# A change to a kernel

A Trainium2 kernel in raw Bass. Each change is traced through the code before it is run; then its result is given, and at the end why.

## The inputs

From the reference program:

~~~python
kernel_name = 'mk_gnn_resnorm_d1_gnn_r8_579c97'
_drawn_inputs = setup_inputs
def setup_inputs(seed: int=0):
    np.random.seed(seed)
    _w = jnp.asarray
    def _rec_inputs():
        import jax
        import jax.numpy as jnp
        _gk = jax.random.key(seed)
        x = -0.0001006 + 1 * jax.random.normal(jax.random.fold_in(_gk, 1), (6250, 96), jnp.float32)
        _s = jax.random.randint(jax.random.fold_in(_gk, 2), (50000,), 0, 6250, jnp.int32)
        _d = jax.random.randint(jax.random.fold_in(_gk, 3), (50000,), 0, 6250, jnp.int32)
        _loop = jnp.arange(6250, dtype=jnp.int32)
        src = jnp.concatenate([_s, _d, _loop])
        dst = jnp.concatenate([_d, _s, _loop])
        _o = jnp.argsort(dst, stable=True)
        src = src[_o]
        dst = dst[_o]
        return (x, src, dst)
    x, src, dst = _rec_inputs()
    def _L0_gnn_setup():
        import jax, jax.numpy as jnp
        import numpy as np
        N_NODES = 6250
        N_EDGES = 100000
        D_MODEL = 96
        HEADS = 4
        key = jax.random.key(seed)
        ks = jax.random.split(key, 6)
        scale = 1.0 / np.sqrt(D_MODEL)
        return {'embeds': jax.random.normal(ks[0], (N_NODES, D_MODEL), dtype=jnp.float32), 'qW': jax.random.normal(ks[1], (D_MODEL, D_MODEL), dtype=jnp.float32) * scale, 'kW': jax.random.normal(ks[2], (D_MODEL, D_MODEL), dtype=jnp.float32) * scale, 'vW': jax.random.normal(ks[3], (D_MODEL, D_MODEL), dtype=jnp.float32) * scale, 'rows': jax.random.randint(ks[4], (N_EDGES,), 0, N_NODES, dtype=jnp.int32), 'cols': jax.random.randint(ks[5], (N_EDGES,), 0, N_NODES, dtype=jnp.int32)}
    _L0_gnn_all = _L0_gnn_setup()
    _L0_gnn_in = {k: v for k, v in _L0_gnn_all.items() if k in ('qW', 'kW', 'vW')}
    del _L0_gnn_all
    return {'x': x, 'src': src, 'dst': dst, 'L0_gnn_qW': _L0_gnn_in['qW'], 'L0_gnn_kW': _L0_gnn_in['kW'], 'L0_gnn_vW': _L0_gnn_in['vW']}
def setup_inputs(seed=0):
    import zlib
    import numpy as np
    out = dict(_drawn_inputs(seed))
    spreads = {}
    factors = {}
    for name, (base, spread) in spreads.items():
        noise = np.random.default_rng([zlib.crc32(name.encode()), seed]).standard_normal(out[name].shape)
        drawn = base * np.exp(spread * noise) if base else spread * noise
        out[name] = jnp.asarray(drawn.astype(out[name].dtype))
    for name, factor in factors.items():
        out[name] = (out[name] * factor).astype(out[name].dtype)
    return out
~~~

## The kernel

This version passes the check below. Parts that the changes do not touch are left out, as marked.

~~~python
import concourse.bass as bass
from concourse import mybir
from contextlib import ExitStack
def gnn(nc, x, src, dst, qW, kW, vW, out):
    f32, i32, u16 = mybir.dt.float32, mybir.dt.int32, mybir.dt.uint16
    f16, bf16 = mybir.dt.float16, mybir.dt.bfloat16
    ALU = mybir.AluOpType
    ACT = mybir.ActivationFunctionType
    AX = mybir.AxisListType
    P = 128
    N, D = x.shape
    E = src.shape[0]
    HEADS = 4
    DH = D // HEADS
    NB = (N + P - 1) // P
    LASTB = N - (NB - 1) * P
    EP, EC = 125, E // 125
    assert EP * EC == E
    RW = D + HEADS
    U = 5
    R = 8
    SU = 10
    KD = 4
    L = 2
    LS = (3, 4, 4, 4, 4)
    Y = 6
    GC = [140, 110, 130, 160, 160, 150]
    G = len(GC)
    assert sum(GC) == EC and all(c % SU == 0 for c in GC)
    PAD = NB * (P - 1)
    TS, GT, left = [], [], 0
    for g, c in enumerate(GC):
        held = EP * c + left
# ... lines 34 to 39 left out
    PAIRS = -(-NB // 2)
    assert PAIRS % U == 0
    MT = 2 * PAIRS
    GT.append(MT + alone)
    XC = PAD // P + U
    GW = [t + XC for t in GT[:-1]] + GT[-1:]
    NCH = -(-max(TS) // P)
    IW = P * NCH + 1
    assert XC <= min(GT) and max(GW) <= 3 * P and NCH <= 4
    H = SU
    GK = [c // H for c in GC]
    ROUNDS = [[(k, min(k + 10, K)) for k in range(0, K, 10)] for K in GK]
    TV0 = [sum(len(r) for r in ROUNDS[:g]) for g in range(G + 1)]
    KMAX = max(GK)
    C0 = [sum(GC[:g]) for g in range(G + 1)]
    V0 = [c // SU for c in C0]
    B0 = [sum(GT[:g]) // U for g in range(G + 1)]
    T0 = [b * U for b in B0]
    NT, NBT = T0[G], B0[G]
    NG = NBT - PAIRS // U
    MB = B0[G - 1]
    CMAX, TMAX = max(GC), max(TS)
    assert TMAX + 1 <= 512 and P * TMAX < 1 << 16 and IW >= max(GW)
    PC = 7
    NPC = NB // PC
    assert NPC * PC == NB
    PLAN = []
    def gathered(n):
        if not isinstance(n, int) or n >= MB + MT // U:
            return n - PAIRS // U
        return n if n < MB else MB + (n - MB) // 2
    def last_use(k):
        if k < MB:
            return k
        return MB + 2 * (k - MB) + 1 if k < MB + PAIRS // U else k + PAIRS // U
    def plan_iters(m, count, units=()):
        units = list(units) + [()] * (count - len(units))
        PLAN.append(("iters", m, 0, units))
        return m + count
    def plan_last(m):
        looped = max(m, MB + MT // U + 1)
        PLAN.append(("iters", m, 0, [()] * (looped - m)))
        reps = max(0, NBT - L - looped) // R
        PLAN.append(("loop", looped, reps))
        PLAN.append(("iters", looped + reps * R, 0, [()] * (NBT + 2 - looped - reps * R)))
    def shares(count, parts):
        return [count * k // parts for k in range(parts + 1)]
    def plan():
        def rank(g):
            return ([f"mark{i}" for i in range(4)] + [f"tally{r}" for r in range(len(ROUNDS[g]))]
                    + ["pair0", "pair1", "pair2", "pay", "count", "base0", "base1", "bounds"]
                    + [f"sel{i}" for i in range(7)] + ["table", "tree", "own"])
# ... lines 92 to 125 left out
    kv_dram = nc.dram_tensor("kv_table", [NB * P, 2 * D], f32).ap()
    with ExitStack() as ctx:
        def sb(name, shape, dt):
            return ctx.enter_context(nc.sbuf_tensor(name, shape, dt))
        def pb(name, shape, dt):
            return ctx.enter_context(nc.psum_tensor(name, shape, dt))
        def sem(name):
            return ctx.enter_context(nc.semaphore(name))
        iota_i = sb("iota_i", [P, IW], i32)
        iota_f = sb("iota_f", [P, IW], f32)
        iota_s = sb("iota_s", [P, P, SU], f16)
        pos_h = sb("pos_h", [EP, GC[0]], f16)
        iota_u = sb("iota_u", [P, NB], u16)
        part_i = sb("part_i", [P, 1], i32)
        part_f = sb("part_f", [P, 1], f32)
        ident_f = sb("ident_f", [P, P], f32)
        iota_t = sb("iota_t", [P, P, U], bf16)
        ident_bf = sb("ident_bf", [P, P], bf16)
        tri_h = sb("tri_h", [P, P], f16)
        ones_h = sb("ones_h", [P, P], f16)
        last_p = sb("last_p", [P, 1], f32)
        weigh_h = sb("weigh_h", [P, P], f16)
        rows_f = sb("rows_f", [P, 4], f32)
        times_f = sb("times_f", [P, 4], f32)
        plus_f = sb("plus_f", [P, 4], f32)
        ident_h = sb("ident_h", [P, P], f16)
        w_all = sb("w_all", [D, 3 * D], f32)
        xlast = sb("xlast", [P, D], f32)
        qt = sb("qt", [P, NB, D], f32)
        acc = sb("acc", [P, NB, RW], f32)
        src_i = sb("src_i", [EP, EC], i32)
        dst_i = sb("dst_i", [EP, EC], i32)
        tmp_i = sb("tmp_i", [EP, CMAX], i32)
        bin_u = sb("bin_u", [EP, CMAX], u16)
        pay_a = sb("pay_a", [EP, EC], f16)
        pay_b = sb("pay_b", [EP, EC], f16)
        pos_p = sb("pos_p", [EP, EC], f16)
        pos_t = sb("pos_t", [EP, EC], f32)
        rank_u = sb("rank_u", [EP, CMAX], u16)
        same_u = sb("same_u", [EP, CMAX], u16)
        steps_m = sb("steps_m", [P, max(NB * CMAX, 2 * NPC * PC * D)], f16)
        place_m = sb("place_m", [EP, max(14 * CMAX, 6 * P * SU)], u16)
        kst_m = sb("kst_m", [EP, NB * (KMAX + 2)], f16)
        kb_m = sb("kb_m", [EP, NB * (KMAX + 2)], u16)
        cnt_f = sb("cnt_f", [EP, NB], f32)
        cnt = sb("cnt", [EP, NB], f16)
        step_i = sb("step_i", [EP, NB], i32)
        step_lo = sb("step_lo", [EP, NB], i32)
        need_i = sb("need_i", [P, NB], i32)
        need = sb("need", [P, NB], f32)
        whole_i = sb("whole_i", [P, NB], i32)
        whole = sb("whole", [P, NB], f32)
        rest_i = sb("rest_i", [P, NB], i32)
        rest = sb("rest", [P, NB], f32)
        ends = sb("ends", [P, 4, NB], f32)
# ... lines 181 to 183 left out
        extra = sb("extra", [P, 1], f32)
        coef = sb("coef", [NB, 4], f16)
        after = sb("after", [NB, IW], f16)
        wafter = sb("wafter", [NB, max(GW)], f16)
        where = sb("where", [P, NCH], f32)
        whose = sb("whose", [P, NCH], f32)
        choice = sb("choice", [P, NCH, max(GW)], f16)
        broken = sb("broken", [P, NCH, NB], f16)
        goes_on = sb("goes_on", [NB, P * NCH], f16)
        dif = sb("dif", [P, 2, P * NCH], f16)
        turned = sb("turned", [P, 2, NCH, P], f16)
        part = sb("part", [NB, 2, P], f16)
        over = sb("over", [P, 2, XC], f16)
        over_b = sb("over_b", [1, XC], f16)
        firstp = sb("firstp", [P, NB], f32)
        endp = sb("endp", [P, NB], f32)
        LW = P * SU
        lhs_m = place_m[:, 0:6 * LW].bitcast(f16)
        lhs_1 = lhs_m[:, 0:2 * LW].rearrange("p (i q c) -> p i q c", i=2, c=SU)
        lhs_a = lhs_m[:, 2 * LW:4 * LW].rearrange("p (i q c) -> p i q c", i=2, c=SU)
        lhs_b = lhs_m[:, 4 * LW:6 * LW].rearrange("p (i q c) -> p i q c", i=2, c=SU)
        theta = steps_m[0:EP, 0:2 * SU * (TMAX + 1)].rearrange("p (i c t) -> p i c t", i=2, c=SU)
        cum_a = sb("cum_a", [P, max(TMAX + 1, max(GT))], f32)
        cum_b = sb("cum_b", [P, TMAX + 1], f32)
        bits_a = sb("bits_a", [P, max(GT)], i32)
        bits_b = sb("bits_b", [P, max(GT)], i32)
        spread_f = cum_a
        flip = sb("flip", [EP, CMAX], i32)
        dst_s = sb("dst_s", [P, NG * U], i32)
        loc_s = sb("loc_s", [P, NT], bf16)
        blk_s = sb("blk_s", [1, NT], i32)
        kv = sb("kv", [P, R, U, 2 * D], f32)
        ohb = sb("ohb", [P, 4, P, U], bf16)
        onehT = sb("onehT", [P, 2, U * P], f32)
        oneh = sb("oneh", [P, 2, U, P], f32)
        T1 = TS[0] + 1
        iota_d = oneh[:, :, :, :].rearrange("p i u n -> p (i u n)").bitcast(f16)[:, 0:T1 * KD]
        iota_d = iota_d.rearrange("p (t c) -> p t c", c=KD)
        theta_d = onehT[0:EP, :, :].rearrange("p i n -> p (i n)").bitcast(f16)[:, 0:2 * T1 * KD]
        theta_d = theta_d.rearrange("p (i t c) -> p i t c", i=2, c=KD)
        prod = sb("prod", [P, 2, U * D], f32)
# ... lines 225 to 229 left out
        both = sb("both", [P, NB], f32)
# ... lines 231 to 237 left out
        CH = PC * D
        stg = kv_m[:, 0:3 * 3 * CH].rearrange("p (i b d) -> p i b d", i=3, d=3 * D)
        xc = acc_m[:, 0:4 * CH].rearrange("p (i b d) -> p i b d", i=4, d=D)
        xT = [acc_m[0:D, 4 * CH + i * PC * P:4 * CH + (i + 1) * PC * P].rearrange("p (b n) -> p b n", n=P)
              for i in range(2)]
        def end_bufs(memory, first):
            return [memory[:, i * CH:(i + 1) * CH].rearrange("p (b d) -> p b d", d=D)
                    for i in range(first, first + NPC)]
        xe = end_bufs(steps_m[:, 0:2 * NPC * CH].bitcast(f32), 0)
        yout = end_bufs(kv_m, 0)
        PARTS = [(0, 1), (1, 3), (3, 5), (5, NPC)]
        HALF = 4
        ps_a = pb("ps_a", [P, 512], f32)
        ps_b = pb("ps_b", [P, 512], f32)
        ps_t = [pb(f"ps_t{i}", [P, 512], f32) for i in range(2)]
        ps_q = [pb(f"ps_q{i}", [P, 512], f32) for i in range(2)]
        ps_r = [pb(f"ps_r{i}", [P, 512], f32) for i in range(2)]
        ps_p = ps_r + ps_t
        ps_last = [ps_r[(NBT - 1) % R % 2]] + ps_q + ps_t
        s_x = [sem(f"s_x{i}") for i in range(4)]
        s_xe = [sem(f"s_xe{i}") for i in range(NPC)]
        s_two = sem("s_two")
        s_xl = sem("s_xl")
        s_w = sem("s_w")
        s_src = [sem("s_src0"), sem("s_src1")]
        s_dst = sem("s_dst")
# ... lines 264 to 285 left out
        s_lhs_a = sem("s_lhs_a")
        s_lhs = sem("s_lhs")
# ... lines 288 to 290 left out
        s_bin = sem("s_bin")
        s_dif = sem("s_dif")
# ... lines 293 to 298 left out
        s_cum = sem("s_cum")
# ... lines 300 to 325 left out
        def wait(eng, s, v):
            if not (isinstance(v, int) and v <= 0):
                eng.wait_ge(s, v)
        def follow(eng, tiles, unit, pieces):
            for what in PLAN:
# ... lines 331 to 335 left out
                elif what[0] == "iters":
                    _, m0, g, units = what
                    for k, vs in enumerate(units):
                        late = eng is nc.tensor
                        sorts = [(g, v - late, (v - late) % 2) for v in vs if V0[g] <= v - late < V0[g + 1]]
                        tiles(m0 + k, (m0 + k) % R, sorts if unit else ())
                elif what[2]:
                    _, m0, reps = what
# ... lines 344 to 346 left out
        def sort_stretch(eng, unit, g, v0, v1):
            if not unit:
                return
            a = min(v1, v0 + 2)
            b = a + max(0, v1 - 1 - a) // 2 * 2
            for v in range(v0, a):
                unit(g, v, v % 2)
            if b > a:
                with eng.Fori(a, b - 1, 2) as i:
                    for k in range(2):
                        unit(g, i + k, (a + k) % 2)
            for v in range(b, v1):
                unit(g, v, v % 2)
        def there(n):
            return not isinstance(n, int) or 0 <= n < NBT
        def blocks_of(engine, n):
            return nc.values_load_multi_w_load_instructions(
                blk_s[0:1, bass.ds(n * U, U)], engines=[engine], min_val=0, max_val=NB - 1,
                skip_runtime_bounds_check_because="clamped when the table is made")[1]
        block = ctx.enter_context(nc.Block())
        @block.sync
        def _(sp):
            def load_x(i, to, slot_sem):
                n = PC if i < NPC - 1 else PC - 1
                sp.dma_start(to[:, 0:n, :],
                             x[i * PC * P:(i * PC + n) * P, :].rearrange("(b p) d -> p b d", p=P)).then_inc(slot_sem, 16)
            src_rows = src.rearrange("(p c) -> p c", c=EC)
            sp.dma_start(src_i[:, 0:GC[0]], src_rows[:, 0:GC[0]]).then_inc(s_src[0], 16)
            load_x(0, xc[:, 0], s_x[0])
            for i, w in enumerate((qW, kW, vW)):
                sp.dma_start(w_all[:, i * D:(i + 1) * D], w).then_inc(s_w, 16)
            load_x(1, xc[:, 1], s_x[1])
            sp.dma_start(dst_i[:, :], dst.rearrange("(p c) -> p c", c=EC)).then_inc(s_dst, 16)
            for i in (2, 3):
                load_x(i, xc[:, i], s_x[i])
            sp.wait_ge(s_xpad, 1)
            sp.dma_start(xlast[0:LASTB, :], x[(NB - 1) * P:N, :]).then_inc(s_xl, 16)
            sp.dma_start(src_i[:, GC[0]:EC], src_rows[:, GC[0]:EC]).then_inc(s_src[1], 16)
            kv_rows = kv_dram.rearrange("(i b p) d -> i p b d", p=P, b=PC)
            for i in range(NPC):
# ... lines 387 to 390 left out
                sp.dma_start(kv_rows[i], stg[:, i % 3, :, D:3 * D]).then_inc(s_kvst[i % 3], 16)
            sp.wait_ge(s_bin, V0[G])
            for i in range(NPC):
                load_x(i, xe[i], s_xe[i])
# ... lines 395 to 406 left out
        def _(pool):
# ... lines 408 to 416 left out
            def copy_q(i):
                pool.wait_ge(s_prjc, PC * (i + 1))
                nc.gpsimd.tensor_copy(qt[:, i * PC:(i + 1) * PC, :], stg[:, i % 3, :, 0:D]).then_inc(s_qi, 1)
# ... lines 420 to 426 left out
            for g in range(G):
                pool.wait_ge(s_sorted, g + 1)
                for n in range(B0[g], B0[g + 1] if g < G - 1 else NG):
# ... lines 430 to 435 left out
                    for u in range(U):
# ... lines 437 to 439 left out
                        ).then_inc(s_kv[nm], 16)
            pool.wait_ge(s_bin, V0[G])
            for i in range(NPC):
                pool.wait_ge(s_den, 1 if i == 0 else 2)
                wait(pool, s_two, i)
                y = acc[:, i * PC:(i + 1) * PC, 0:D].rearrange("p b (h d) -> p b h d", h=HEADS)
                nc.gpsimd.tensor_tensor(y, y, den[:, i * PC:(i + 1) * PC, :].unsqueeze(3)
                                        .to_broadcast([P, PC, HEADS, DH]), ALU.mult).then_inc(s_div, 1)
        @block.tensor
        def _(pe):
            def transpose_x(i):
                pe.wait_ge(s_x[i % 4], 16 * (i // 4 + 1))
                if i == 0:
                    pe.wait_ge(s_const, 1)
                if i == NPC - 1:
                    pe.wait_ge(s_xl, 16)
                for h, (a, b) in enumerate(((0, 4), (4, PC))):
                    wait(pe, s_xtc, 2 * i + h - 1)
                    for j in range(a, b):
                        xb = xlast[:, :] if i * PC + j == NB - 1 else xc[:, i % 4, j, :]
                        last = nc.tensor.transpose(ps_q[h][0:D, (j - a) * P:(j - a + 1) * P], xb, ident_f[:, :])
                    last.then_inc(s_xt, 1)
            def project(i):
                for j in range(PC):
                    b = i * PC + j
                    if j == 0 or j == 4:
                        pe.wait_ge(s_xtc, 2 * i + 1 + (j == 4))
                    if j == 0 and i == 0:
                        pe.wait_ge(s_w, 48)
                    wait(pe, s_prjc, b - 3)
                    nc.tensor.matmul(ps_p[b % 4][:, 0:3 * D], xT[i % 2][:, j, :], w_all[:, :],
                                     start=True, stop=True).then_inc(s_prj, 1)
            def tally(g, r):
                C, K = GC[g], GK[g]
# ... lines 474 to 476 left out
                if r == 0:
                    pe.wait_ge(s_mark, g + 1)
                    wait(pe, s_sorted, g)
                if r >= 2:
                    pe.wait_ge(s_tev, TV0[g] + r - 1)
                for j in range(H):
                    last = nc.tensor.matmul(ps[0:EP, 0:NB * (b - a)], ident_h[0:EP, 0:EP],
                                            marks[:, :, j * K + a:j * K + b], start=j == 0, stop=j == H - 1)
                last.then_inc(s_tally, 1)
            def count(g):
                pe.wait_ge(s_cnt, g + 1)
                nc.tensor.matmul(ps_a[:, 0:NB], tri_h[0:EP, :], cnt[:, :], start=True, stop=True)
                nc.tensor.matmul(ps_a[:, 64:64 + NB], ones_h[0:EP, :], cnt[:, :],
                                 start=True, stop=True).then_inc(s_pre, 1)
            def table(g):
                w = GW[g] if g < G - 1 else alone
                pe.wait_ge(s_after, g + 1)
                nc.tensor.matmul(ps_a[:, 0:w], weigh_h[0:NB, :], wafter[:, 0:w], start=True, stop=g == 0)
                if g:
                    nc.tensor.matmul(ps_a[:, 0:XC], ones_h[0:1, :], over_b[0:1, :], start=False, stop=True)
                for k in range(NCH):
                    for i in range(2):
                        last = nc.tensor.matmul(ps_a[:, 480 + 2 * k:482 + 2 * k], after[:, k * P + i:(k + 1) * P + i],
                                                coef[:, 2 * i:2 * i + 2], start=i == 0, stop=i == 1)
                last.then_inc(s_tab, 1)
            def turn(g):
                if g:
                    pe.wait_ge(s_choose, g + 1)
                    pe.wait_ge(s_part, g)
                for i, ps in enumerate((ps_a, ps_b)):
                    pe.wait_ge(s_dif, 2 * g + i + 1)
                    for k in range(NCH):
                        to = ps[:, k * P:(k + 1) * P]
                        last = nc.tensor.matmul(to, dif[:, i, k * P:(k + 1) * P], ident_h[:, :],
                                                start=True, stop=g == 0)
                        if g:
                            last = nc.tensor.matmul(to, goes_on[:, k * P:(k + 1) * P], part[:, i, :],
                                                    start=False, stop=True)
                    last.then_inc(s_turn, 1)
            def pick(g):
                w, parts = GW[g], [(k, min(P, TS[g] - k * P)) for k in range(-(-TS[g] // P))]
                pe.wait_ge(s_choose, g + 1)
                for i, ps in enumerate((ps_a, ps_b)):
                    pe.wait_ge(s_turned, 2 * g + i + 1)
                    for k, n in parts:
                        last = nc.tensor.matmul(ps[:, 0:w], turned[0:n, i, k, :], choice[0:n, k, 0:w],
                                                start=k == 0, stop=g == 0 and k == len(parts) - 1)
                    if g:
                        at = 0 if g < G - 1 else MT
                        last = nc.tensor.matmul(ps[:, at:at + XC], ident_h[:, :], over[:, i, :], start=False, stop=True)
                    if g < G - 1:
                        for k, n in parts:
                            last = nc.tensor.matmul(ps[0:NB, 3 * P:4 * P], broken[0:n, k, :], turned[0:n, i, k, :],
                                                    start=k == 0, stop=k == len(parts) - 1)
                    last.then_inc(s_pick, 1)
            def unit(g, v, vm):
                w = TS[g] + 1
                first = isinstance(v, int) and v == V0[g]
                last = isinstance(v, int) and v == V0[g + 1] - 1
                if first:
                    pe.wait_ge(s_blk, g + 1)
                pe.wait_ge(s_theta, v + 1)
                for ps, lhs, s_made in ((ps_a, lhs_a, s_lhs_a), (ps_b, lhs_b, s_lhs)):
                    pe.wait_ge(s_made, v + 1)
                    for j in range(SU):
                        steps = theta_d[:, vm, :, j] if g == 0 and j < KD else theta[:, vm, j, 0:w]
                        mm = nc.tensor.matmul(ps[:, 0:w], lhs[:, vm, :, j], steps,
                                              start=first and j == 0, stop=last and j == SU - 1)
                    if last and ps is ps_a:
                        mm.then_inc(s_half, 1)
                mm.then_inc(s_bin, 1)
            def tiles(m, mm, sorts):
                n, nm = m + 1, (mm + 1) % R
                if there(n):
                    blks = blocks_of(mybir.EngineType.PE, n)
                    if isinstance(n, int) and n == 0:
                        pe.wait_ge(s_qi, NPC)
                    pe.wait_ge(s_oneT, n + 1)
                    wait(pe, s_prod, n - 1)
                    for u in range(U):
                        last = nc.tensor.matmul(ps_q[nm % 2][:, u * D:(u + 1) * D],
                                                onehT[:, nm % 2, u * P:(u + 1) * P],
                                                qt[:, bass.ds(blks[u], 1), :].rearrange("p a d -> p (a d)"),
                                                start=True, stop=True)
                    last.then_inc(s_q, 1)
                n, nm = m - 1, (mm - 1) % R
                if there(n):
                    pe.wait_ge(s_wv, n + 1)
                    pe.wait_ge(s_onf, n + 1)
                    wait(pe, s_acc, U * (n - 1))
                    for u in range(U):
                        final = isinstance(n, int) and n == NBT - 1
                        to = ps_last[u][:, 0:RW] if final else ps_r[nm % 2][:, u * RW:(u + 1) * RW]
                        last = nc.tensor.matmul(to, oneh[:, nm % 2, u, :], wv[:, nm % 2, u, :],
                                                start=True, stop=True)
                        if final:
                            last.then_inc(s_last, 1)
                    if not final:
                        last.then_inc(s_res, 1)
                n, nm = m + 2, (mm + 2) % R
                if there(n):
                    pe.wait_ge(s_one, n + 1)
                    wait(pe, s_oneT, n - 1)
                    for u in range(U):
                        last = nc.tensor.transpose(ps_t[nm % 2][:, u * P // 2:(u + 1) * P // 2].bitcast(bf16),
                                                   ohb[:, nm % 4, :, u], ident_bf[:, :])
                    last.then_inc(s_ot, 1)
                for sort in sorts:
                    unit(*sort)
# ... lines 586 to 588 left out
        def _(act):
            act.wait_ge(s_ramp, 1)
            nc.scalar.activation(iota_s[:, :, :], iota_f[:, 0:P].unsqueeze(2).to_broadcast([P, P, SU]), ACT.Copy)
            nc.scalar.activation(iota_d, iota_f[:, 0:T1].unsqueeze(2).to_broadcast([P, T1, KD]), ACT.Copy)
            nc.scalar.activation(iota_t[:, :, :], iota_f[:, 1:P + 1].unsqueeze(2).to_broadcast([P, P, U]),
                                 ACT.Copy).then_inc(s_wide, 1)
            def copy_xt(i):
                for h, (a, b) in enumerate(((0, 4), (4, PC))):
                    act.wait_ge(s_xt, 2 * i + h + 1)
                    wait(act, s_prj, (i - 2) * PC + b)
                    nc.scalar.activation(xT[i % 2][:, a:b, :].rearrange("p b n -> p (b n)"),
                                         ps_q[h][0:D, 0:(b - a) * P], ACT.Copy).then_inc(s_xtc, 1)
            def project(i):
                if i >= 3:
                    act.wait_ge(s_qi, i - 2)
                    act.wait_ge(s_kvst[i % 3], 16 * (i // 3))
                for j in range(PC):
                    b = i * PC + j
                    act.wait_ge(s_prj, b + 1)
                    nc.scalar.activation(stg[:, i % 3, j, :], ps_p[b % 4][:, 0:3 * D],
                                         ACT.Copy).then_inc(s_prjc, 1)
            def unit(g, v, vm, halves=(0, 1)):
                if isinstance(v, int) and v == V0[g]:
                    act.wait_ge(s_pos, g + 1)
                if 0 in halves:
                    wait(act, s_bin, v - 1)
                    act.sem_inc(s_past, 1)
                w = TS[g] + 1
                for j in range(KD if g == 0 else 0, SU):
                    if j * 2 // SU in halves:
                        last = nc.scalar.activation(theta[:, vm, j, 0:w], iota_f[0:EP, 0:w], ACT.Sign, scale=-1.0,
                                                    bias=pos_t[:, bass.ds(v * SU + j, 1)])
                if 1 in halves:
                    last.then_inc(s_theta, 1)
            def tally(g, r):
                K = GK[g]
                a, b = ROUNDS[g][r]
                if r == 0:
                    wait(act, s_pos, g)
                act.wait_ge(s_tally, TV0[g] + r + 1)
                kst = kst_m[:, 0:NB * (K + 2)].rearrange("p (b k) -> p b k", b=NB)
                nc.scalar.activation(kst[:, :, 2 + a:2 + b],
                                     (ps_a, ps_b)[r % 2][0:EP, 0:NB * (b - a)].rearrange("p (b k) -> p b k", b=NB),
                                     ACT.Copy).then_inc(s_tev, 1)
            def lower(g):
                w = TS[g] + 1
                act.wait_ge(s_half, g + 1)
                wait(act, s_sorted, g)
                nc.scalar.activation(cum_a[:, 0:w], ps_a[:, 0:w], ACT.Copy).then_inc(s_cum, 1)
                act.wait_ge(s_bin, V0[g + 1])
                nc.scalar.activation(cum_b[:, 0:w], ps_b[:, 0:w], ACT.Copy).then_inc(s_cum, 1)
            def turn(g):
                wait(act, s_pick, 2 * g)
                for i, ps in enumerate((ps_a, ps_b)):
                    act.wait_ge(s_turn, 2 * g + i + 1)
                    nc.scalar.activation(turned[:, i, :, :], ps[:, 0:P * NCH].rearrange("p (k n) -> p k n", n=P),
                                         ACT.Copy).then_inc(s_turned, 1)
            def tiles(m, mm, sorts):
                if sorts:
                    unit(*sorts[0], halves=(0,))
                n, nm = m, mm
                if there(n):
                    act.wait_ge(s_clip, n + 1)
                    nc.scalar.activation(wv[:, nm % 2, :, D:RW],
                                         clipped[:, nm % 2, :].rearrange("p (u h) -> p u h", h=HEADS),
                                         ACT.Exp).then_inc(s_exp, 1)
                n, nm = m + 2, (mm + 2) % R
                if there(n):
                    wait(act, s_q, n - 1)
                    act.wait_ge(s_ot, n + 1)
                    nc.scalar.activation(onehT[:, nm % 2, :], ps_t[nm % 2][:, 0:U * P // 2].bitcast(bf16),
                                         ACT.Copy).then_inc(s_oneT, 1)
                n, nm = m + 1, (mm + 1) % R
                if there(n):
                    wait(act, s_res, n - 1)
                    act.wait_ge(s_one, n + 1)
                    nc.scalar.activation(oneh[:, nm % 2, :, :], ohb[:, nm % 4, :, :].rearrange("p n u -> p u n"),
                                         ACT.Copy).then_inc(s_onf, 1)
                if sorts:
                    unit(*sorts[0], halves=(1,))
                for sort in sorts[1:]:
                    unit(*sort)
            follow(act, tiles, unit, {"lift": copy_xt, "project": project, "lower": lower, "turn": turn,
                                      **{f"tally{r}": lambda g, r=r: tally(g, r) for r in range(max(len(r) for r in ROUNDS))}})
            act.wait_ge(s_wv, NBT)
            def root(j):
                a, b = PARTS[j][0] * PC, PARTS[j][1] * PC
                act.wait_ge(s_var, j + 1)
                nc.scalar.activation(std[:, a:b], var[:, a:b], ACT.Sqrt).then_inc(s_std, 1)
            root(0)
            for j, (a, b) in enumerate(PARTS):
                act.wait_ge(s_inv, j + 1)
                for i in range(a, min(b, NPC - 1)):
                    for k in range(PC if i < NPC - 2 else HALF):
# ... lines 683 to 689 left out
        def _(dve):
            own = [0]
            def link(ins):
                own[0] += 1
                ins.then_inc(s_own, 1)
                dve.wait_ge(s_own, own[0])
# ... lines 696 to 710 left out
            def group_views(g):
                C, K = GC[g], GK[g]
                return (C, steps_m[0:EP, 0:NB * C].rearrange("p (b c) -> p b c", b=NB),
                        place_m[:, 0:14 * C].rearrange("p (b c) -> p b c", c=C),
                        kst_m[:, 0:NB * (K + 2)].rearrange("p (b k) -> p b k", b=NB),
                        kb_m[:, 0:NB * (K + 2)].rearrange("p (b k) -> p b k", b=NB))
            def mark(g, i):
                C, c0, c1 = GC[g], C0[g], C0[g + 1]
                s, t = src_i[:, c0:c1], tmp_i[:, 0:C]
                steps = group_views(g)[1]
                if i == 0:
                    if g < 2:
                        dve.wait_ge(s_src[g], 16)
                    link(nc.vector.tensor_scalar(t, s, 7, None, ALU.logical_shift_right))
                    link(nc.vector.tensor_copy(bin_u[:, 0:C], t))
                    link(nc.vector.tensor_scalar(flip[:, 0:C], s, 7, 1, ALU.logical_shift_right, ALU.bitwise_and))
                    link(nc.vector.tensor_scalar(flip[:, 0:C], flip[:, 0:C], float(P - 1), None, ALU.mult))
                for b in range(NB * i // 4, NB * (i + 1) // 4):
                    last = nc.vector.tensor_scalar(steps[:, b, :], bin_u[:, 0:C], float(b), None, ALU.is_equal)
                if i == 3:
                    last.then_inc(s_mark, 1)
            def pay(g):
                C, c0, c1 = GC[g], C0[g], C0[g + 1]
                s, d, t = src_i[:, c0:c1], dst_i[:, c0:c1], tmp_i[:, 0:C]
                if g == 0:
                    dve.wait_ge(s_dst, 16)
                link(nc.vector.tensor_scalar(s, s, P - 1, 3, ALU.bitwise_and, ALU.logical_shift_left))
                link(nc.vector.tensor_scalar(t, d, 10, None, ALU.logical_shift_right))
                link(nc.vector.scalar_tensor_tensor(pay_a[:, c0:c1], s, 8.0, t, ALU.add, ALU.add))
                link(nc.vector.tensor_scalar(t, d, 1023, None, ALU.bitwise_and))
                link(nc.vector.tensor_copy(pay_b[:, c0:c1], t))
                if g == 0:
                    for held in (pay_a, pay_b):
                        twice = held[:, c0:c1].rearrange("p (v c) -> p v c", c=SU)[:, :, 0:KD]
                        link(nc.vector.tensor_scalar(twice, twice, 2.0, None, ALU.mult))
            def pair(g, i):
                C, K = GC[g], GK[g]
                if i == 0:
                    link(nc.vector.tensor_scalar(rank_u[:, 0:K], bin_u[:, 0:K], 0.0, None, ALU.mult))
                for d in range(1 + 3 * i, 4 + 3 * i):
                    to = rank_u if d == 1 else same_u
                    link(nc.vector.tensor_tensor(to[:, d * K:C], bin_u[:, d * K:C], bin_u[:, 0:C - d * K],
                                                 ALU.is_equal))
                    if d > 1:
                        link(nc.vector.tensor_tensor(rank_u[:, d * K:C], rank_u[:, d * K:C], same_u[:, d * K:C],
                                                     ALU.add))
            def count(g):
                K = GK[g]
# ... lines 759 to 814 left out
            def table(g):
# ... lines 816 to 833 left out
                elif g < G - 1:
                    nc.vector.scalar_tensor_tensor(extra[:, :], wlast, float(-GT[g]), extra[:, :], ALU.add, ALU.add)
                nc.vector.tensor_scalar(whose[:, :], to[:, :, 1], float(-P * 8), None, ALU.add).then_inc(s_blk, 1)
                dve.wait_ge(s_blk, g + 1)
            def in_turns(a):
                return a.rearrange("p (q h r) -> p q h r", h=2, r=U)
            def by_half(a):
                return a.rearrange("p (q r h) -> p q h r", h=2, r=U)
# ... lines 842 to 855 left out
            def base(g, i):
                K = GK[g]
                n = 4 if K > 20 else 2
                for q in range(n * i // 2, n * (i + 1) // 2):
                    b0, b1 = NB * q // n, NB * (q + 1) // n
                    a, b = b0 * (K + 2), b1 * (K + 2)
                    link(nc.vector.tensor_tensor_scan(kb_m[:, a:b], kst_m[:, a:b], kst_m[:, a:b],
                                                      0.0 if b0 == 0 else endp[0:EP, b0 - 1:b0], ALU.add, ALU.max))
            def select(g, i):
                C, steps, pl, _, kb = group_views(g)
                K, n = GK[g], NB // 7
                bs = slice(n * i, n * (i + 1))
                to = pl[:, 0:n, :] if i == 0 else pl[:, n:2 * n, :]
                link(nc.vector.tensor_tensor(to.rearrange("p b (j k) -> p b j k", k=K),
                                             steps[:, bs, :].rearrange("p b (j k) -> p b j k", k=K),
                                             kb[:, bs, 1:K + 1].unsqueeze(2).to_broadcast([EP, n, H, K]), ALU.mult))
                if i:
                    link(nc.vector.tensor_tensor(pl[:, 0:n, :], pl[:, 0:n, :], pl[:, n:2 * n, :], ALU.add))
            def tree(g):
                C, _, pl, _, _ = group_views(g)
                for n, h in ((7, 3), (4, 2), (2, 1)):
                    link(nc.vector.tensor_tensor(pl[:, 0:h, :], pl[:, 0:h, :], pl[:, n - h:n, :], ALU.add))
            def own_position(g):
                C, _, pl, _, _ = group_views(g)
                c0, c1 = C0[g], C0[g + 1]
                t, s = tmp_i[:, 0:C], src_i[:, c0:c1]
                link(nc.vector.tensor_tensor(t, pl[:, 0, :], rank_u[:, 0:C], ALU.add))
                link(nc.vector.scalar_tensor_tensor(s, t, P - 1, flip[:, 0:C], ALU.bitwise_and, ALU.bitwise_xor))
                link(nc.vector.tensor_copy(pos_p[:, c0:c1], s))
                link(nc.vector.tensor_scalar(t, t, 7, None, ALU.logical_shift_right))
                if g == 0:
                    link(nc.vector.tensor_scalar(pos_h[:, :], t, 0.5, None, ALU.add))
                nc.vector.tensor_scalar(pos_t[:, c0:c1], t, 0.5, None, ALU.add).then_inc(s_pos, 1)
                dve.wait_ge(s_pos, g + 1)
            def unit(g, v, vm, between=lambda i: None):
                if isinstance(v, int) and v == 0:
                    dve.wait_ge(s_wide, 1)
                wait(dve, s_bin, v - 1)
                cols = bass.ds(v * SU, SU)
                def spread(a):
                    return a[:, cols].unsqueeze(1).to_broadcast([EP, P, SU])
                if g == 0:
                    nc.vector.tensor_tensor(theta_d[:, vm, :, :], iota_d[0:EP, :, :],
                                            pos_h[:, cols].unsqueeze(1).to_broadcast([EP, T1, SU])[:, :, 0:KD],
                                            ALU.is_le)
                wait(dve, s_lhs, v - 1)
                nc.vector.tensor_tensor(lhs_1[:, vm, :, :], iota_s[0:EP, :, :], spread(pos_p),
                                        ALU.is_equal).then_inc(s_one_lhs, 1)
                between(0)
                dve.wait_ge(s_one_lhs, v + 1)
                nc.vector.tensor_tensor(lhs_a[:, vm, :, :], lhs_1[:, vm, :, :], spread(pay_a),
                                        ALU.mult).then_inc(s_lhs_a, 1)
                between(1)
                nc.vector.tensor_tensor(lhs_b[:, vm, :, :], lhs_1[:, vm, :, :], spread(pay_b),
                                        ALU.mult).then_inc(s_lhs, 1)
            def differ(g):
                T = TS[g]
                if g == 0:
                    dve.wait_ge(s_zero, 1)
                for i, cum in enumerate((cum_a, cum_b)):
                    dve.wait_ge(s_cum, 2 * g + i + 1)
                    nc.vector.tensor_tensor(dif[:, i, 0:T], cum[:, 0:T], cum[:, 1:T + 1],
                                            ALU.subtract).then_inc(s_dif, 1)
            def pick(g):
                T, t0 = GT[g], T0[g]
                to = loc_s[:, t0:t0 + T]
                a, b, pad = bits_a[:, 0:T], bits_b[:, 0:T], spread_f[:, 0:T]
                dve.wait_ge(s_pick, 2 * g + 1)
                link(nc.vector.tensor_copy(a, ps_a[:, 0:T]))
                at = iota_i[:, 0:T]
                link(nc.vector.tensor_scalar(at, a, 4, None, ALU.logical_shift_right))
                nc.vector.tensor_scalar(pad, at, 0.0, part_f[:, 0:1], ALU.is_equal, ALU.mult)
                nc.vector.tensor_copy(to, at)
                nc.vector.tensor_scalar(a, a, 14, 9, ALU.bitwise_and, ALU.logical_shift_left)
                dve.wait_ge(s_pick, 2 * g + 2)
# ... lines 931 to 949 left out
            coming = {}
            def tiles(m, mm, sorts):
                def add_up(u):
                    n, nm = m - 2, (mm - 2) % R
                    if there(n):
                        wait(dve, s_acc, n * U + u)
                        from_ps = ps_r[nm % 2][:, u * RW:(u + 1) * RW]
                        if isinstance(n, int) and n == NBT - 1:
                            dve.wait_ge(s_last, u + 1)
                            from_ps = ps_last[u][:, 0:RW]
                        at = acc[:, bass.ds(blks[u], 1), :].rearrange("p a d -> p (a d)")
                        nc.vector.tensor_tensor(at, at, from_ps, ALU.add).then_inc(s_acc, 1)
                def build():
                    n, nm = m + 2, (mm + 2) % R
                    if there(n):
                        wait(dve, s_ot, n - 3)
                        wait(dve, s_onf, n - 3)
                        nc.vector.tensor_tensor(ohb[:, nm % 4, :, :], iota_t[:, :, :],
                                                loc_s[:, bass.ds(n * U, U)].unsqueeze(1).to_broadcast([P, P, U]),
                                                ALU.is_equal).then_inc(s_one, 1)
                def multiply():
                    n, nm = m, mm
                    if there(n):
                        k, km = gathered(n), (gathered(n) if isinstance(n, int) else nm - PAIRS // U) % R
                        dve.wait_ge(s_kv[km], (k - km) * (16 * U // R) + 16 * U)
                        dve.wait_ge(s_q, n + 1)
                        nc.vector.tensor_tensor(prod[:, nm % 2, :].rearrange("p (u d) -> p u d", u=U),
                                                ps_q[nm % 2][:, 0:U * D].rearrange("p (u d) -> p u d", u=U),
                                                kv[:, km, :, 0:D], ALU.mult).then_inc(s_prod, 1)
                def weigh():
                    n, nm = m - 1, (mm - 1) % R
                    if there(n):
                        km = (gathered(n) if isinstance(n, int) else nm - PAIRS // U) % R
                        dve.wait_ge(s_exp, n + 1)
                        nc.vector.tensor_tensor(
                            wv[:, nm % 2, :, 0:D].rearrange("p u (h d) -> p u h d", h=HEADS),
                            kv[:, km, :, D:2 * D].rearrange("p u (h d) -> p u h d", h=HEADS),
                            wv[:, nm % 2, :, D:RW].unsqueeze(3).to_broadcast([P, U, HEADS, DH]),
                            ALU.mult).then_inc(s_wv, 1)
                def reduce():
                    n, nm = m, mm
                    if there(n):
                        dve.wait_ge(s_prod, n + 1)
                        nc.vector.tensor_reduce(score[:, nm % 2, :],
                                                prod[:, nm % 2, :].rearrange("p (h d) -> p h d", d=DH),
                                                axis=AX.X, op=ALU.add).then_inc(s_score, 1)
                def clip():
                    n, nm = m, mm
                    if there(n):
                        dve.wait_ge(s_score, n + 1)
                        nc.vector.tensor_scalar(clipped[:, nm % 2, :], score[:, nm % 2, :], -10.0, 10.0,
                                                ALU.max, ALU.min).then_inc(s_clip, 1)
# ... lines 1002 to 1061 left out
            def spread_of(j):
                a, b = PARTS[j][0] * PC, PARTS[j][1] * PC
                dve.wait_ge(s_bn, PARTS[j][1])
                nc.vector.tensor_tensor(var[:, a:b], stats[:, a:b, 2], stats[:, a:b, 5], ALU.add)
                nc.vector.tensor_tensor(both[:, a:b], stats[:, a:b, 1], stats[:, a:b, 4], ALU.add)
                link(nc.vector.tensor_tensor(apart[:, a:b], stats[:, a:b, 1], stats[:, a:b, 4], ALU.subtract))
                nc.vector.tensor_scalar(var[:, a:b], var[:, a:b], 1.0 / D, 1e-5, ALU.mult, ALU.add)
                link(nc.vector.scalar_tensor_tensor(apart[:, a:b], apart[:, a:b], 0.25, apart[:, a:b],
                                                    ALU.mult, ALU.mult))
                nc.vector.tensor_tensor(var[:, a:b], var[:, a:b], apart[:, a:b], ALU.add).then_inc(s_var, 1)
            def scale_of(j):
                a, b = PARTS[j][0] * PC, PARTS[j][1] * PC
                dve.wait_ge(s_std, j + 1)
                link(nc.vector.reciprocal(inv[:, a:b], std[:, a:b]))
                nc.vector.scalar_tensor_tensor(shift[:, a:b], both[:, a:b], -0.5, inv[:, a:b],
                                               ALU.mult, ALU.mult).then_inc(s_inv, 1)
# ... lines 1078 to 1096 left out
_INS = ['x', 'src', 'dst', 'L0_gnn_qW', 'L0_gnn_kW', 'L0_gnn_vW']
_OUTS = [((6250, 96), 'float32')]
def kernel(**inputs):
# ... lines 1100 to 1105 left out
    for name in _INS:
        a = _np.ascontiguousarray(inputs[name])
        arrays[f"in_{name}_dram"] = a
        args.append(nc.dram_tensor(f"in_{name}_dram", a.shape, _mybir.dt.from_np(a.dtype), kind="ExternalInput").ap())
    for i, (shape, dtype) in enumerate(_OUTS):
        dt = _mybir.dt.from_np(_np.dtype(dtype))
        args.append(nc.dram_tensor(f"out_{i}_dram", shape, dt, kind="ExternalOutput").ap())
# ... lines 1113 to 1117 left out
~~~

## The check

Each version is built for the chip and then run in the instruction-level simulator with its race detector on. The run must end, and the outputs must be finite and agree with the reference within bounds. A version can fail by a data race, a semaphore race, a deadlock, NaN or inf, wrong values, a read of memory that it has not written, or a refusal by the build. The simulator fills memory that was never written with NaN and refuses most reads of bytes that still belong to an earlier tile. The race detector takes semaphore waits and drains, with what follows from them, as order. Queue order serves between TensorE's matmuls and transposes, except in the row-tile case below; on another engine it does not order a compute instruction's write after an earlier compute instruction's read, whatever the distance. It also counts as data races, when nothing orders them, two engines on one PSUM bank and 32-partition quadrant, reads included; two matmuls from different row tiles of one tiling mode into one bank and quadrant; and two Pool instructions in which different Q7 cores both read or both write the same 16 partitions, the cores being counted from each operand's start partition. A wait on an engine's compute instruction covers its earlier compute instructions. Most reads of SBUF or PSUM bytes last written under another tensor's name are refused, padding included.

## Change 1, to the kernel above

~~~diff
--- before.py
+++ after.py
@@ -157,9 +157,7 @@
         dst_i = sb("dst_i", [EP, EC], i32)
         tmp_i = sb("tmp_i", [EP, CMAX], i32)
         bin_u = sb("bin_u", [EP, CMAX], u16)
-        pay_a = sb("pay_a", [EP, EC], f16)
-        pay_b = sb("pay_b", [EP, EC], f16)
-        pos_p = sb("pos_p", [EP, EC], f16)
+        held = sb("held", [EP, 3, CMAX], f16)
         pos_t = sb("pos_t", [EP, EC], f32)
         rank_u = sb("rank_u", [EP, CMAX], u16)
         same_u = sb("same_u", [EP, CMAX], u16)
@@ -197,7 +195,11 @@
         over_b = sb("over_b", [1, XC], f16)
         firstp = sb("firstp", [P, NB], f32)
         endp = sb("endp", [P, NB], f32)
+        ps_b_m = pb("ps_b", [P, 512], f32)
         LW = P * SU
+        held_b = ps_b_m[0:EP, :].bitcast(f16)[:, 0:3 * CMAX].rearrange("p (i c) -> p i c", i=3)
+        def payload(g):
+            return [(held_b if g else held)[:, i, 0:GC[g]] for i in range(3)]
         lhs_m = place_m[:, 0:6 * LW].bitcast(f16)
         lhs_1 = lhs_m[:, 0:2 * LW].rearrange("p (i q c) -> p i q c", i=2, c=SU)
         lhs_a = lhs_m[:, 2 * LW:4 * LW].rearrange("p (i q c) -> p i q c", i=2, c=SU)
@@ -248,7 +250,7 @@
         PARTS = [(0, 1), (1, 3), (3, 5), (5, NPC)]
         HALF = 4
         ps_a = pb("ps_a", [P, 512], f32)
-        ps_b = pb("ps_b", [P, 512], f32)
+        ps_b = ps_b_m
         ps_t = [pb(f"ps_t{i}", [P, 512], f32) for i in range(2)]
         ps_q = [pb(f"ps_q{i}", [P, 512], f32) for i in range(2)]
         ps_r = [pb(f"ps_r{i}", [P, 512], f32) for i in range(2)]
@@ -357,6 +359,8 @@
                         unit(g, i + k, (a + k) % 2)
             for v in range(b, v1):
                 unit(g, v, v % 2)
+        def sums_of(g):
+            return (ps_a, ps_b) if g == 0 else (ps_a[:, 0:256], ps_a[:, 256:512])
         def there(n):
             return not isinstance(n, int) or 0 <= n < NBT
         def blocks_of(engine, n):
@@ -536,13 +540,14 @@
                 if first:
                     pe.wait_ge(s_blk, g + 1)
                 pe.wait_ge(s_theta, v + 1)
-                for ps, lhs, s_made in ((ps_a, lhs_a, s_lhs_a), (ps_b, lhs_b, s_lhs)):
+                for to, lhs, s_made in zip(sums_of(g), (lhs_a, lhs_b), (s_lhs_a, s_lhs)):
                     pe.wait_ge(s_made, v + 1)
                     for j in range(SU):
                         steps = theta_d[:, vm, :, j] if g == 0 and j < KD else theta[:, vm, j, 0:w]
-                        mm = nc.tensor.matmul(ps[:, 0:w], lhs[:, vm, :, j], steps,
-                                              start=first and j == 0, stop=last and j == SU - 1)
-                    if last and ps is ps_a:
+                        mm = nc.tensor.matmul(to[:, 0:w], lhs[:, vm, :, j], steps,
+                                              start=first and j == 0 and (g == 0 or lhs is lhs_a),
+                                              stop=last and j == SU - 1 and (g == 0 or lhs is lhs_b))
+                    if last and lhs is lhs_a:
                         mm.then_inc(s_half, 1)
                 mm.then_inc(s_bin, 1)
             def tiles(m, mm, sorts):
@@ -632,11 +637,14 @@
                                      ACT.Copy).then_inc(s_tev, 1)
             def lower(g):
                 w = TS[g] + 1
+                sums = sums_of(g)
                 act.wait_ge(s_half, g + 1)
                 wait(act, s_sorted, g)
-                nc.scalar.activation(cum_a[:, 0:w], ps_a[:, 0:w], ACT.Copy).then_inc(s_cum, 1)
+                if g:
+                    act.wait_ge(s_bin, V0[g + 1])
+                nc.scalar.activation(cum_a[:, 0:w], sums[0][:, 0:w], ACT.Copy).then_inc(s_cum, 1)
                 act.wait_ge(s_bin, V0[g + 1])
-                nc.scalar.activation(cum_b[:, 0:w], ps_b[:, 0:w], ACT.Copy).then_inc(s_cum, 1)
+                nc.scalar.activation(cum_b[:, 0:w], sums[1][:, 0:w], ACT.Copy).then_inc(s_cum, 1)
             def turn(g):
                 wait(act, s_pick, 2 * g)
                 for i, ps in enumerate((ps_a, ps_b)):
@@ -732,16 +740,17 @@
             def pay(g):
                 C, c0, c1 = GC[g], C0[g], C0[g + 1]
                 s, d, t = src_i[:, c0:c1], dst_i[:, c0:c1], tmp_i[:, 0:C]
+                upper, lower = held[:, 0, 0:C], held[:, 1, 0:C]
                 if g == 0:
                     dve.wait_ge(s_dst, 16)
                 link(nc.vector.tensor_scalar(s, s, P - 1, 3, ALU.bitwise_and, ALU.logical_shift_left))
                 link(nc.vector.tensor_scalar(t, d, 10, None, ALU.logical_shift_right))
-                link(nc.vector.scalar_tensor_tensor(pay_a[:, c0:c1], s, 8.0, t, ALU.add, ALU.add))
+                link(nc.vector.scalar_tensor_tensor(upper, s, 8.0, t, ALU.add, ALU.add))
                 link(nc.vector.tensor_scalar(t, d, 1023, None, ALU.bitwise_and))
-                link(nc.vector.tensor_copy(pay_b[:, c0:c1], t))
+                link(nc.vector.tensor_copy(lower, t))
                 if g == 0:
-                    for held in (pay_a, pay_b):
-                        twice = held[:, c0:c1].rearrange("p (v c) -> p v c", c=SU)[:, :, 0:KD]
+                    for part_of in (upper, lower):
+                        twice = part_of.rearrange("p (v c) -> p v c", c=SU)[:, :, 0:KD]
                         link(nc.vector.tensor_scalar(twice, twice, 2.0, None, ALU.mult))
             def pair(g, i):
                 C, K = GC[g], GK[g]
@@ -881,7 +890,12 @@
                 t, s = tmp_i[:, 0:C], src_i[:, c0:c1]
                 link(nc.vector.tensor_tensor(t, pl[:, 0, :], rank_u[:, 0:C], ALU.add))
                 link(nc.vector.scalar_tensor_tensor(s, t, P - 1, flip[:, 0:C], ALU.bitwise_and, ALU.bitwise_xor))
-                link(nc.vector.tensor_copy(pos_p[:, c0:c1], s))
+                link(nc.vector.tensor_copy(held[:, 2, 0:C], s))
+                if g:
+                    words = [a.rearrange("p (i c) -> p i c", i=3)[:, :, 0:C // 2]
+                             for a in (ps_b_m[0:EP, 0:3 * CMAX // 2].bitcast(i32),
+                                       held[:, :, :].rearrange("p i c -> p (i c)").bitcast(i32))]
+                    nc.vector.tensor_scalar(words[0], words[1], 0, None, ALU.bitwise_or)
                 link(nc.vector.tensor_scalar(t, t, 7, None, ALU.logical_shift_right))
                 if g == 0:
                     link(nc.vector.tensor_scalar(pos_h[:, :], t, 0.5, None, ALU.add))
@@ -892,21 +906,23 @@
                     dve.wait_ge(s_wide, 1)
                 wait(dve, s_bin, v - 1)
                 cols = bass.ds(v * SU, SU)
+                here = cols if g == 0 else slice(v * SU - C0[g], v * SU - C0[g] + SU)
+                upper, lower, place = payload(g)
                 def spread(a):
-                    return a[:, cols].unsqueeze(1).to_broadcast([EP, P, SU])
+                    return a[:, here].unsqueeze(1).to_broadcast([EP, P, SU])
                 if g == 0:
                     nc.vector.tensor_tensor(theta_d[:, vm, :, :], iota_d[0:EP, :, :],
                                             pos_h[:, cols].unsqueeze(1).to_broadcast([EP, T1, SU])[:, :, 0:KD],
                                             ALU.is_le)
                 wait(dve, s_lhs, v - 1)
-                nc.vector.tensor_tensor(lhs_1[:, vm, :, :], iota_s[0:EP, :, :], spread(pos_p),
+                nc.vector.tensor_tensor(lhs_1[:, vm, :, :], iota_s[0:EP, :, :], spread(place),
                                         ALU.is_equal).then_inc(s_one_lhs, 1)
                 between(0)
                 dve.wait_ge(s_one_lhs, v + 1)
-                nc.vector.tensor_tensor(lhs_a[:, vm, :, :], lhs_1[:, vm, :, :], spread(pay_a),
+                nc.vector.tensor_tensor(lhs_a[:, vm, :, :], lhs_1[:, vm, :, :], spread(upper),
                                         ALU.mult).then_inc(s_lhs_a, 1)
                 between(1)
-                nc.vector.tensor_tensor(lhs_b[:, vm, :, :], lhs_1[:, vm, :, :], spread(pay_b),
+                nc.vector.tensor_tensor(lhs_b[:, vm, :, :], lhs_1[:, vm, :, :], spread(lower),
                                         ALU.mult).then_inc(s_lhs, 1)
             def differ(g):
                 T = TS[g]
~~~

### Trace

1. The hunks in order.
- `pay_a`, `pay_b`, `pos_p` (each [EP, EC] f16) become one `held` [125, 3, 160] f16.
- `ps_b_m` takes over the PSUM tensor "ps_b". `held_b` is an f16 view of it and `payload(g)` picks a view. `ps_b = ps_b_m`.
- `sums_of(g)`: group 0 keeps both banks, later groups use columns 0:256 and 256:512 of `ps_a`.
- PE `unit`: new targets and new start/stop flags.
- ACT `lower`: new sources, and an `s_bin` wait before the first copy when g > 0.
- DVE `pay`, `own_position`, `unit`: write `held`, copy it to PSUM as i32, read through `payload`.

2. Space. Three 1700-byte rows leave and one 960-byte row arrives, so SBUF shrinks. PSUM still has ps_a, ps_b, two ps_t, two ps_q and two ps_r: 8 banks of 2 KiB.

3. Views. `ps_b_m[0:EP, 0:3 * CMAX // 2]` is 240 words, split into 3 rows of 80 words. `held` is 480 halves = 240 words, split the same way. `held_b` takes halves 0:480 in 3 rows of 160, which is the same byte layout. The copy moves C//2 words per row: 55 for g=1, 65 for g=2, 80 for g=3 and 4, 75 for g=5. All C are even, so halves 0:C are all copied. Unit reads reach v*SU - C0[g] + 10 <= C, so nothing unwritten is read. All the PSUM views carry one tensor name.

4. Legality of the PSUM copy. A narrow VectorE write to PSUM would break the rule on 4-byte writes that the Trainium skill gives under "PSUM — Partial Sum Buffer". Here the output is i32 and `bitwise_or` with 0 keeps raw bits, so the f16 pairs arrive intact. The unit reads are f16 at even byte addresses, which is allowed. Each `tensor_tensor` has one PSUM input, since `iota_s` and `lhs_1` are in SBUF.

5. Order around the copy. `link(nc.vector.tensor_copy(held[:, 2, 0:C], s))` waits before the copy reads. The copy itself has no increment, but the next `link(... logical_shift_right)` is later on DVE and is waited for, and so is `s_pos`. A wait covers earlier instructions of that engine, so unit reads come after the copy.

6. Does a dynamic v reach `slice(v * SU - C0[g], ...)`? `sort_stretch` passes a loop value in its Fori, and group 0 takes `cols = bass.ds(...)`. The "iters" branch takes v from Python lists filtered by `V0[g] <= v - late < V0[g + 1]`, so v is an integer there. Which groups get a stretch sits in a left-out line. No fault is shown.

7. Reuse of `held`. Group 0's units read it in SBUF and `pay(1)` rewrites it. The list from `rank` puts mark before pay, and marks overwrite `steps_m`, where group 0's theta lives, so rank(1) follows sort(0). The links in mark(1) and pair(1) cover the last unit's reads. For g >= 1 the units read only PSUM, and `held` is rewritten after further links.

8. Who else touches ps_b while it holds the payload? tally(g) writes it and ACT evacuates it before `kst_m` is scanned by `base(g)`, which comes before own in the rank list. The DVE wait on `s_tev` is in a left-out part, but the scan needs that data. pick(g-1) is behind the `s_mark` wait of tally(g). The table writes only ps_a. The unit matmuls of g >= 1 write only ps_a. turn(g) writes ps_b in its i=1 half, after `pe.wait_ge(s_dif, 2 * g + i + 1)`, which follows `s_cum` 2g+2, then `s_bin` V0[g+1], then the PE wait on `s_lhs` of the last unit. The payload reads are finished by then.

9. Accumulation bits in the shared bank. For g >= 1 the first unit's j=0 matmul with lhs_a has start True, which clears the bits of the whole bank on all four quadrants. The first lhs_b matmul has start False, finds clear bits at 256: and overwrites; its next nine add. The second unit's lhs_a adds at 0:w and nothing clears again. A start on lhs_b would have wiped lhs_a's bits, and the new condition avoids that. Group 0 keeps its own starts in two banks.

10. Do the halves fit? w = TS[g]+1, and the TS formula is left out. The longest group has 125*160 = 20000 entries; with PAD = 49*127 = 6223 that is about 205 tiles, and with a full leftover added as well about 253. Both stay within 256, though no assert states it.

11. Table leftovers at `ps_a[:, 480...]`. DVE reads them before `s_blk`, and the first unit waits for `s_blk` g+1. The wider use of ps_a is therefore behind that read.

12. `lower` for g >= 1. Both copies read ps_a. The first now waits for `s_bin` V0[g+1], so no lhs_b matmul is in flight while ACT reads the bank. PE's increments do not depend on `lower`, so no cycle appears.

13. Can turn(g) overwrite ps_a while the second `lower` copy still reads it? Before, the second copy read ps_b, so `s_dif` 2g+1 was enough for turn's i=0 half. Now the second copy reads `ps_a[:, 256:512]`, and `s_dif` 2g+1 follows only `s_cum` 2g+1. That wait alone leaves a bank conflict between PE and ACT. For g >= 1, however, turn also has `pe.wait_ge(s_choose, g + 1)` and `pe.wait_ge(s_part, g)`.

14. Does `s_choose` cover it? If DVE issues choose(g) after differ(g), the increment follows DVE's wait for `s_cum` 2g+2 and the second copy is done. If tile iterations stand between lower and turn, the PE waits on `s_oneT` and `s_onf` cover ACT's earlier copies as well. Both placements are in the left-out plan and choose. The printed waits fit differ first: turn for g=0 goes without `s_choose`, pick always waits for it, and turn for g > 0 waits for it before using `goes_on`. With choose ahead of differ those waits would all be redundant. This leans towards ordered but is not proved.

15. The i=1 half of turn writes ps_b while ACT reads `turned` data from ps_a: separate banks, unchanged. DVE `pick` still reads ps_a and ps_b after `s_pick`.

16. Weighing. Views, dtypes, start flags, payload lifetime and reuse of `held` all close. The riskiest new access is ACT's second `lower` copy out of `ps_a[:, 256:512]` against turn's first matmuls; the line most likely to close it is `pe.wait_ge(s_choose, g + 1)`. If it does not, the first failure would be a data race on the ps_a bank. The forecast is a pass, with that reservation.

Verdict before the run: it passes the check (chance of passing: 66 in 100).

### Result

The version failed with a data race.

~~~text
PsumBankConflict: PSUM bank conflict (core 0): PE WRITE(ps_a) and the earlier Activation READ(ps_a) both use PSUM bank 1, partitions 0-31, and nothing orders them: the earlier instruction is Activation instruction #309 and engine PE is only synchronized with Activation instructions through #308.
Prior Instruction I-15689 : ACT Activation wait:S[s_bin]>=25 out=[dt.float32@cum_b_set:[[254, 128], [1, 205]]] in=[dt.float32@ps_a_set+256:[[512, 128], [1, 205]], 0, 1, 0] func=ActivationFunctionType.Copy  update:S[s_cum]++1
Current Instruction I-4726 :  PE Matmult wait:S[s_dif]>=3 out=[dt.float32@ps_a_set:[[512, 128], [1, 128]]] in=[dt.float16@ident_h_set:[[128, 128], [1, 128]], dt.float16@dif_set:[[512, 128], [1, 128]]] start_tensor_calc=True stop_tensor_calc=False tile_size=(128, 128) tile_position=(0, 0) 
~~~

## Trying a fix

Step 13 found this fault: Matmult I-4726, released by `s_dif` >= 3 (g = 1), overwrites ps_a while Activation #309, I-15689, reads `ps_a_set+256`. Its `s_choose` and `s_part` waits did not help. The first half must await `s_dif` 2g+2, as `differ` raises that after both copies.

~~~diff
--- before.py
+++ after.py
@@ -509,5 +509,5 @@
                     pe.wait_ge(s_part, g)
                 for i, ps in enumerate((ps_a, ps_b)):
-                    pe.wait_ge(s_dif, 2 * g + i + 1)
+                    pe.wait_ge(s_dif, 2 * g + (2 if g else i + 1))
                     for k in range(NCH):
                         to = ps[:, k * P:(k + 1) * P]
~~~

For g > 0 the count 2g+2 follows DVE's wait for `s_cum` 2g+2, so both ACT copies out of ps_a are complete before PE writes it. `differ` needs nothing from `turn` between its two increments, so no cycle appears, and group 0 keeps its counts. With w = 205 for g = 1, the halves likely fit for all groups. A fault in the payload bank, hidden until now, is the remaining risk; a pass is more likely. Chance of passing: 84 in 100.

The patched version passed the check.

The run confirms that the wait closes the race and that none other shows; the patched version was not run on a chip. It cures the fault with more order than needed. "The first half must await `s_dif` 2g+2" is too strong: `s_cum` 2g+2 beside the old wait suffices. PE's first half gives up its overlap with the second subtraction. That all groups fit is guessed from left-out lines.

## Why change 1 failed

The rule goes by bank and quadrant, not by columns: the check counts two unordered accesses of two engines to one bank and quadrant as a race, and the Trainium skill states the same under "PSUM — Partial Sum Buffer". The write and the read here share no column.

Before the change the second copy in `lower` read `ps_b`, and the first write to `ps_b` in `turn` waited for the second `s_dif` count, which follows that copy.

On a chip an overlap would raise `PSUM_COLLISION` and can corrupt the read, as that page measures; whether the two meet in time is not run.

The trace in hindsight. Step 13 reached the exact pair. Steps 14 and 16 then let `pe.wait_ge(s_choose, g + 1)` likely close it, on the assumption that choose follows differ. The argument was that the wait would otherwise be redundant, yet a redundant wait is harmless and its presence does not show where choose stands. Choose's place is not printed, and no printed line closes the gap, so the doubt should have weighed more than the guess.

Step 14's second ground, tile iterations between `lower` and `turn`, is too loose: PE's `tiles(m)` waits for an `s_oneT` that ACT raised in `tiles(m - 1)` and an `s_onf` from `tiles(m - 2)`, so by those two waits a single iteration would not cover `lower`. Step 10's sums are estimates; the message gives a width only for group 1. Step 8's order for writes to `ps_b` held in the run of the patched version.

To carry over. When two PSUM results that were handed over one by one are merged into one bank, another engine's next access to that bank, in the quadrants they share, must be ordered after the last read of both; a per-half semaphore such as `s_dif` 2g+1 covers only the first.
